# A change to a kernel

A Trainium2 kernel in Tile for eight cores. Each change is traced through the code before it is run; then its result is given, and at the end why.

## The inputs

From the reference program:

~~~python
kernel_name = 'mk_prb_d2_jaxref_r8_1b3f9f'
~~~

The reference program's inputs, by name, type and shape, before any split over the cores:

~~~text
L0_attn_seq: bfloat16 [4, 256, 256]
L0_attn_w_norm: bfloat16 [256]
L0_attn_w_qkv: bfloat16 [256, 6144]
L0_attn_w_out: bfloat16 [2048, 256]
L0_attn_pm: bfloat16 [2, 32, 16, 64]
L0_ffn_weight: bfloat16 [256, 256]
L0_ffn_bias: bfloat16 [256]
L0_ffn_ln_gamma: bfloat16 [256]
L0_ffn_ln_beta: bfloat16 [256]
L1_attn_w_qkv: bfloat16 [2560, 256]
L1_attn_w_o: bfloat16 [256, 2048]
L1_ffn_w_fc: bfloat16 [1024, 256]
L1_ffn_w_proj: bfloat16 [256, 1024]
~~~

## The kernel

This version passes the check below.

~~~python
import contextlib
import numpy as np
import ml_dtypes
from concourse import mybir
import concourse.bass as bass
from concourse.libnrt import PhysicalAddress, get_dma_mask_from_physical, logical_to_physical_core_id
AF = mybir.ActivationFunctionType
ALU = mybir.AluOpType
AX = mybir.AxisListType
BF = mybir.dt.bfloat16
F32 = mybir.dt.float32
EPS32 = float(np.finfo(np.float32).eps)
def input_shard_spec():
    return {
        "L0_attn_seq": (("core_a", "core_b"), None, None),
        "L0_attn_w_out": (("core_a", "core_b", "hbm"), None),
        "L0_attn_pm": (None, ("core_a", "core_b", "hbm"), None, None),
        "L1_attn_w_o": (None, "hbm"),
    }
def _tables():
    i = np.arange(32, dtype=np.float64)
    inv = 1.0 / 10000.0 ** (2.0 * i / 64.0)
    ang = inv[:, None] * np.arange(256, dtype=np.float64)[None, :]
    c, s = np.cos(ang), np.sin(ang)
    J = np.zeros((128, 128))
    for m in range(128):
        J[m + 32 if m % 64 < 32 else m - 32, m] = 1.0 if m % 64 < 32 else -1.0
    t = np.concatenate([np.concatenate([c] * 4, 0), np.concatenate([-s, s, -s, s], 0), np.concatenate([s] * 4, 0), J], 1)
    return np.ascontiguousarray(t.astype(np.float32).astype(ml_dtypes.bfloat16))
def kernel(tc, ins, outs):
    nc = tc.nc
    with (
        tc.sbuf_pool(name="sb", bufs=1) as P,
        tc.sbuf_pool(name="wk", bufs=3) as W,
        tc.psum_pool(name="pbig", bufs=4) as PB,
        tc.psum_pool(name="pmm", bufs=3) as PM,
        tc.psum_pool(name="pfl", bufs=1) as PF,
    ):
        with tc.manual_schedule():
            _body(tc, nc, ins, outs[0], P, W, PB, PM, PF)
def _body(tc, nc, ins, out, P, W, PB, PM, PF):
    V, S, G, T = nc.vector, nc.scalar, nc.gpsimd, nc.tensor
    def bcast(ap, n):
        return ap.unsqueeze(2).to_broadcast([ap.shape[0], ap.shape[1], n])
    def fl(ap):
        n = len(ap.shape)
        return ap.rearrange("p a b -> p (a b)") if n == 3 else ap.rearrange("p a b c -> p (a b c)")
    def mm():
        return PM.tile([128, 512], F32, name="mmps", tag="mmps")
    def mmb():
        return PM.tile([128, 1024], BF, name="mmps", tag="mmps")
    def big():
        return PB.tile([128, 512], F32, name="big", tag="big")
    def bigb():
        return PB.tile([128, 1024], BF, name="big", tag="big")
    def fill(n, cols=512):
        for _ in range(n):
            T.matmul(fps[:, 0:cols], lhsT=ones[:, 0:128], rhs=ones[:, 0:cols], start=True, stop=True)
    ones = P.tile([128, 512], BF, name="ones")
    V.memset(ones[:, 0:128], 1.0)
    V.memset(ones[:, 128:512], 1.0)
    ident = P.tile([128, 128], BF, name="ident")
    G.affine_select(out=ident[:], in_=ones[:, 0:128], pattern=[[-1, 128]], compare_op=ALU.is_equal,
                    fill=0.0, base=0, channel_multiplier=1)
    nident = P.tile([128, 128], BF, name="nident")
    V.tensor_scalar(out=nident[:], in0=ident[:], scalar1=-1.0, scalar2=None, op0=ALU.mult)
    fps = PF.tile([128, 512], F32, name="fps")
    sme = P.tile([128, 8, 20], F32, name="sme")
    sm = P.tile([128, 20], F32, name="sm")
    every = P.tile([128, 2, 8, 256], BF, name="every")
    xs = P.tile([128, 2, 2, 256], BF, name="xs")
    tl = P.tile([128, 2, 256], BF, name="tl")
    tqT = P.tile([128, 2, 256], BF, name="tqT")
    vcol = P.tile([128, 6], F32, name="vcol")
    x = P.tile([128, 2, 256], BF, name="x")
    nc.sync.dma_start(out=x[:], in_=ins["L0_attn_seq"][0].rearrange("(n p) d -> p n d", p=128))
    pm = P.tile([4, 2, 128], BF, name="pm")
    nc.scalar.dma_start(out=pm[:], in_=ins["L0_attn_pm"].rearrange("k (c r) j e -> (k c) r (j e)", r=2)[:, :, 0:128])
    pid = nc.sync.partition_id()
    ph = pid % 2
    l0w = P.tile([128, 2, 256], BF, name="l0w")
    nc.scalar.dma_start(out=l0w[:], in_=ins["L0_ffn_weight"].rearrange("(n p) d -> p n d", p=128))
    wos = P.tile([128, 2, 256], BF, name="wos")
    nc.scalar.dma_start(out=wos[:], in_=ins["L0_attn_w_out"].rearrange("(n p) d -> p n d", p=128))
    wqs = P.tile([128, 2, 256], BF, name="wqs")
    nc.sync.dma_start(out=wqs[:], in_=ins["L0_attn_w_qkv"][:, bass.ds(pid * 256, 256)].rearrange("(n p) o -> p n o", p=128))
    fcs = P.tile([128, 2, 256], BF, name="fcs")
    nc.sync.dma_start(out=fcs[:, 0, :], in_=ins["L1_ffn_w_fc"][bass.ds(pid * 128, 128), :])
    nc.sync.dma_start(out=fcs[:, 1, :].rearrange("p (n c) -> p n c", n=2), in_=ins["L1_ffn_w_proj"][:, bass.ds(pid * 128, 128)].rearrange("(n p) c -> p n c", p=128))
    nc.scalar.preload_act_table_set("gelu_and_others")
    wqkv = ins["L1_attn_w_qkv"]
    wn = P.tile([128, 10, 256], BF, name="wn")
    nc.sync.dma_start(out=wn[:, 8:10, :], in_=wqkv[2048:2560, :].rearrange("(b h p) d -> h p b d", b=2, h=2)[bass.ds(ph, 1)].rearrange("h p b d -> (h p) b d"))
    nc.sync.dma_start(out=wn[:, 0:8, :], in_=wqkv[bass.ds(ph * 1024, 1024), :].rearrange("(n p) d -> p n d", p=128))
    vec = P.tile([6, 128], BF, name="vec")
    hm = P.tile([128, 4], F32, name="hm")
    V.memset(hm[:], -0.5)
    DK = P.tile([128, 2, 4], BF, name="DK")
    V.memset(DK[:], 0.0)
    DV = P.tile([128, 2, 5], BF, name="DV")
    V.memset(DV[:], 0.0)
    onesf = P.tile([128, 128], F32, name="onesf")
    V.memset(onesf[:], 1.0)
    PT = P.tile([41, 256], BF, name="PT")
    V.memset(PT[:], -1.0)
    V.memset(PT[32:41, :], 1.0)
    VA = P.tile([128, 2, 2, 65], BF, name="VA")
    V.memset(VA[:, :, :, 64:65], 1.0)
    hv = nc.vector.partition_id() % 2
    fill(6)
    l0T = mmb()
    for c in range(2):
        for n in range(2):
            T.transpose(l0T[:, c * 256 + n * 128:c * 256 + n * 128 + 128], l0w[:, n, c * 128:(c + 1) * 128], ident[:])
    wtg = P.tile([128, 2, 8, 256], BF, name="wtg")
    stack = contextlib.ExitStack()
    cc = stack.enter_context(tc.collective(replica_groups=[list(range(8))], shared_outs=[sme[:], wtg[:]], sems=3))
    recv = cc.sems
    Bm = P.tile([41, 256], BF, name="Bm")
    vecs = ["L0_attn_w_norm", "L0_ffn_ln_gamma", "L0_ffn_ln_beta"]
    def vload(j):
        G.dma_start(out=vec[2 * j:2 * j + 2, :], in_=ins[vecs[j]].rearrange("(n p) -> n p", p=128))
    for j in range(3):
        vload(j)
    st = P.tile([128, 2, 6], F32, name="st")
    mv = P.tile([128, 2, 2], F32, name="mv")
    for n in range(2):
        V.bn_stats(out=st[:, n, :], in_=x[:, n, :])
    for n in range(2):
        V.bn_aggr(out=mv[:, n, :], in_=st[:, n, :])
    dkv = P.tile([4, 2, 2, 64], BF, name="dkv")
    V.tensor_tensor(out=dkv[:, 0], in0=pm[:, :, 64:128], in1=pm[:, :, 0:64], op=ALU.subtract)
    V.tensor_tensor(out=dkv[:, 1], in0=pm[:, :, 64:128], in1=pm[:, :, 0:64], op=ALU.add)
    rr = P.tile([128, 2, 2], F32, name="rr")
    rw = P.tile([128, 2, 2], F32, name="rw")
    V.tensor_scalar(out=rw[:, 0, :], in0=mv[:, :, 1], scalar1=1.0 + EPS32, scalar2=EPS32 * 1e-5, op0=ALU.mult, op1=ALU.add)
    V.tensor_scalar(out=rw[:, 1, :], in0=mv[:, :, 1], scalar1=1.0 + 1e-5, scalar2=1e-10, op0=ALU.mult, op1=ALU.add)
    G.tensor_tensor(out=rr[:], in0=rw[:], in1=hm[:].rearrange("p (a b) -> p a b", a=2), op=ALU.pow)
    G.dma_start(out=Bm[40:41, :], in_=ins["L0_ffn_bias"].rearrange("(o d) -> o d", o=1))
    dps = bigb()
    for j in range(2):
        T.transpose(dps[:, j * 4:j * 4 + 4], dkv[:, j].rearrange("p a b -> p (a b)"), ident[0:4, 0:4])
    DKf, DVf = fl(DK[:]), fl(DV[:])
    V.tensor_copy(out=DKf[0:64, 0:8:6], in_=dps[0:64, 0:2])
    V.tensor_copy(out=DKf[64:128, 1:8:6], in_=dps[64:128, 0:2])
    V.tensor_copy(out=DVf[0:64, 0:10:7], in_=dps[0:64, 2:4])
    V.tensor_copy(out=DVf[64:128, 1:10:7], in_=dps[64:128, 2:4])
    V.tensor_copy(out=DVf[:, 4:10:5], in_=dps[:, 6:8])
    wqp = bigb()
    for c in range(2):
        for n in range(2):
            T.transpose(wqp[:, c * 256 + n * 128:c * 256 + n * 128 + 128], wqs[:, n, c * 128:(c + 1) * 128], ident[:])
    wqT = P.tile([128, 2, 256], BF, name="wqT")
    V.tensor_copy(out=fl(wqT[:]), in_=wqp[:, 0:512])
    junk = P.tile([128, 512], BF, name="junk")
    lacc = P.tile([128, 1], F32, name="lacc")
    S.activation(out=junk[:], in_=fl(l0w[:]), func=AF.Abs, accum_out=lacc[:])
    for j in range(2):
        S.activation(out=junk[:, 0:256], in_=fcs[:, j, :], func=AF.Abs, accum_out=sm[:, 18 + j:19 + j])
    lps = big()
    T.matmul(lps[:, 0:1], lhsT=onesf[:], rhs=lacc[:], start=True, stop=True)
    vps = bigb()
    T.transpose(vps[:, 0:6], vec[:], ident[0:6, 0:6])
    abp = big()
    for k in range(2):
        for c in range(2):
            T.matmul(abp[:, k * 4:k * 4 + 4], lhsT=wqT[:, c, k * 128:(k + 1) * 128], rhs=DK[:, c, :], start=(c == 0), stop=(c == 1))
    for k in range(2):
        for c in range(2):
            T.matmul(abp[:, 8 + k * 5:13 + k * 5], lhsT=wos[:, c, k * 128:(k + 1) * 128], rhs=DV[:, c, :], start=(c == 0), stop=(c == 1))
    nmr = P.tile([128, 2], F32, name="nmr")
    V.scalar_tensor_tensor(out=nmr[:], in0=mv[:, :, 0], scalar=-1.0, in1=rr[:, 1, :], op0=ALU.mult, op1=ALU.mult)
    V.tensor_scalar(out=xs[:, 0, 0, :], in0=x[:, 0, :], scalar1=mv[:, 0, 0:1], scalar2=rr[:, 0, 0:1], op0=ALU.subtract, op1=ALU.mult)
    lm = P.tile([128, 2], F32, name="lm")
    V.tensor_scalar(out=lm[:, 0:1], in0=lps[:, 0:1], scalar1=0.5 / 65536.0, scalar2=0.5e-5, op0=ALU.mult, op1=ALU.add)
    V.tensor_scalar(out=lm[:, 1:2], in0=lps[:, 0:1], scalar1=-0.5 / 65536.0, scalar2=-0.5e-5, op0=ALU.mult, op1=ALU.add)
    V.tensor_copy(out=vcol[:], in_=vps[:, 0:6])
    V.tensor_copy(out=sm[:, 0:18], in_=abp[:, 0:18])
    V.tensor_scalar(out=xs[:, 0, 1, :], in0=x[:, 1, :], scalar1=mv[:, 1, 0:1], scalar2=rr[:, 0, 1:2], op0=ALU.subtract, op1=ALU.mult)
    cc.remote_dma_broadcast_einops(sme[:], sm[:], remote_sem=recv[0], repeat="R p f -> S p R f")
    cc.wait_inc(recv[0], 16, acquire=[sme[:]])
    tab = P.tile([128, 896], BF, name="tab")
    G.dma_start(out=tab[:], in_=nc.inline_tensor(_tables(), name="ropetab")[:])
    woT = P.tile([128, 8, 256], BF, name="woT")
    for n in range(2):
        S.activation(out=xs[:, 1, n, :], in_=x[:, n, :], func=AF.Identity, scale=rr[:, 1, n:n + 1], bias=nmr[:, n:n + 1])
    tp = mmb()
    for n in range(2):
        for c in range(2):
            T.transpose(tp[:, c * 256 + n * 128:c * 256 + n * 128 + 128], xs[:, 0, n, c * 128:(c + 1) * 128], ident[:])
    tp2 = mmb()
    for n in range(2):
        for c in range(2):
            T.transpose(tp2[:, c * 256 + n * 128:c * 256 + n * 128 + 128], xs[:, 1, n, c * 128:(c + 1) * 128], ident[:])
    xrT = P.tile([128, 2, 128], BF, name="xrT")
    xfT = P.tile([128, 2, 256], BF, name="xfT")
    S.copy(out=xrT[:], in_=tp[:, 0:512].rearrange("p (c t two) -> p c t two", c=2, two=2)[:, :, :, 1])
    V.tensor_scalar(out=fl(tl[:]), in0=l0T[:, 0:512], scalar1=lm[:, 1:2], scalar2=None, op0=ALU.is_lt)
    V.scalar_tensor_tensor(out=fl(tqT[:]), in0=l0T[:, 0:512], scalar=lm[:, 0:1], in1=fl(tl[:]), op0=ALU.is_gt, op1=ALU.subtract)
    for c in range(2):
        S.activation(out=xfT[:, c, :], in_=tp2[:, c * 256:(c + 1) * 256], func=AF.Identity, scale=vcol[:, 2 + c:3 + c], bias=vcol[:, 4 + c:5 + c])
    wT = P.tile([128, 2, 1280], BF, name="wT")
    w2 = bigb()
    for k in range(2):
        for b in range(2):
            T.transpose(w2[:, k * 256 + b * 128:k * 256 + b * 128 + 128], wn[:, 8 + b, k * 128:(k + 1) * 128], ident[:])
    def w0trans(k):
        tile = bigb()
        for b in range(8):
            T.transpose(tile[:, b * 128:(b + 1) * 128], wn[:, b, k * 128:(k + 1) * 128], ident[:])
        return tile
    w0 = [w0trans(0)]
    AB = P.tile([128, 4, 40], BF, name="AB")
    sB = sme[:, :, 8:18].rearrange("p r (k h) -> p k r h", k=2)
    for k in range(2):
        V.tensor_scalar(out=AB[:, k, 0:32].rearrange("p (r h) -> p r h", h=4), in0=sme[:, :, k * 4:k * 4 + 4], scalar1=vcol[:, k:k + 1],
                        scalar2=None, op0=ALU.mult)
    V.tensor_scalar(out=AB[:, 2:4, 0:32].rearrange("p k (r h) -> p k r h", h=4), in0=sB[:, :, :, 0:4], scalar1=0.5, scalar2=None, op0=ALU.mult)
    V.tensor_scalar(out=AB[:, 2:4, 32:40], in0=sB[:, :, :, 4], scalar1=0.5, scalar2=None, op0=ALU.mult)
    dd = big()
    for k in range(2):
        T.matmul(dd[0:32, 0:128], lhsT=AB[:, k, 0:32], rhs=xrT[:, k, :], start=(k == 0), stop=(k == 1))
    S.activation(out=PT[0:32, 1:256:2], in_=dd[0:32, 0:128], func=AF.Tanh, scale=0.0625)
    S.copy(out=wT[:, :, 1024:1280], in_=w2[:, 0:512].rearrange("p (k c) -> p k c", k=2))
    gps = abp[:, 32:48]
    T.matmul(gps.rearrange("p (r s) -> p r s", s=2), lhsT=onesf[:], rhs=sme[:, :, 18:20], start=True, stop=True)
    xps = [mm(), mm()]
    for n in range(2):
        T.matmul(xps[n][:, 0:256], lhsT=ident[:], rhs=x[:, n, :], start=True, stop=False)
    S.copy(out=wT[:, 0, 0:1024], in_=w0[0][:])
    btp = mmb()
    for k in range(2):
        T.transpose(btp[0:40, k * 128:(k + 1) * 128], AB[:, 2 + k, :], ident[:])
    for k in range(2):
        for n in range(2):
            T.matmul(xps[n][:, 0:256], lhsT=xfT[:, k, n * 128:(n + 1) * 128], rhs=tqT[:, k, :], start=False, stop=False)
    gs = P.tile([128, 2], F32, name="gs")
    gam = P.tile([128, 5, 2], F32, name="gam")
    U = 1.0 + EPS32
    TOT = 262144.0
    V.tensor_reduce(out=gs[:], in_=gps.rearrange("p (r s) -> p s r", s=2), axis=AX.X, op=ALU.add)
    V.tensor_scalar(out=gam[:, 1, :], in0=gs[:], scalar1=0.5 / TOT, scalar2=0.5e-6, op0=ALU.mult, op1=ALU.add)
    V.tensor_scalar(out=gam[:, 2, :], in0=gs[:], scalar1=-0.5 / TOT, scalar2=-0.5e-6, op0=ALU.mult, op1=ALU.add)
    V.tensor_scalar(out=gam[:, 3, :], in0=gs[:], scalar1=0.5 * U / TOT, scalar2=0.5e-6 * U, op0=ALU.mult, op1=ALU.add)
    V.tensor_scalar(out=gam[:, 4, :], in0=gs[:], scalar1=-0.5 * U / TOT, scalar2=-0.5e-6 * U, op0=ALU.mult, op1=ALU.add)
    V.tensor_copy(out=Bm[0:40, :], in_=btp[0:40, 0:256])
    for n in range(2):
        T.matmul(xps[n][:, 0:256], lhsT=PT[:, n * 128:(n + 1) * 128], rhs=Bm[:], start=False, stop=True)
    sg = P.tile([128, 2, 2, 256], BF, name="sg")
    sgp = [big(), big()]
    wts = P.tile([128, 2, 256], BF, name="wts")
    def tern(j):
        for i in range(2):
            if j:
                S.activation(out=sg[:, i, j, :], in_=fcs[:, j, :], func=AF.Sign, bias=gam[:, 3 + i, j:j + 1])
            else:
                V.tensor_scalar(out=sg[:, i, j, :], in0=fcs[:, j, :], scalar1=gam[:, 1 + i, j:j + 1], scalar2=None, op0=ALU.is_lt if i else ALU.is_gt)
    def tern_t(j):
        for b in range(2):
            for i in range(2):
                T.matmul(sgp[j][:, b * 128:b * 128 + 128], lhsT=sg[:, i, j, b * 128:(b + 1) * 128], rhs=(nident if i and j == 0 else ident)[:],
                         start=(i == 0), stop=(i == 1))
    x1 = P.tile([128, 2, 256], F32, name="x1")
    wK = P.tile([128, 2, 2, 2, 128], BF, name="wK")
    for k in range(2):
        kw = wT[:, k, 1024:1152].rearrange("p (v e) -> p v e", v=2)
        G.tensor_copy(out=wK[:, k, :, 0, :].rearrange("p v (u e) -> p v u e", u=2),
                      in_=kw.unsqueeze(2).to_broadcast([128, 2, 2, 64]))
        for h in range(2):
            G.tensor_copy(out=wK[:, k, :, 1, :].rearrange("p v (u e) -> p v u e", u=2)[:, :, :, h * 32:h * 32 + 32],
                          in_=kw[:, :, 32 - h * 32:64 - h * 32].unsqueeze(2).to_broadcast([128, 2, 2, 32]))
    st1 = P.tile([128, 2, 6], F32, name="st1")
    mv1 = P.tile([128, 2, 2], F32, name="mv1")
    rv = P.tile([128, 2, 2], F32, name="rv")
    r = P.tile([128, 2, 2], F32, name="r")
    xn = P.tile([128, 2, 256], BF, name="xn")
    xnT = P.tile([128, 2, 256], BF, name="xnT")
    def stats(n):
        V.bn_stats(out=st1[:, n, :], in_=xps[n][:, 0:256])
    def aggr(n):
        V.bn_aggr(out=mv1[:, n, :], in_=st1[:, n, :])
        V.tensor_scalar(out=rv[:, 0, n:n + 1], in0=mv1[:, n, 1:2], scalar1=1e-5, scalar2=None, op0=ALU.add)
        G.tensor_tensor(out=r[:, 0, n:n + 1], in0=rv[:, 0, n:n + 1], in1=hm[:, 0:1], op=ALU.pow)
    def norm(n):
        V.tensor_scalar(out=xn[:, n, :], in0=x1[:, n, :], scalar1=mv1[:, n, 0:1], scalar2=r[:, 0, n:n + 1],
                        op0=ALU.subtract, op1=ALU.mult)
    def normT(n):
        xnp = mmb()
        for c in range(2):
            T.transpose(xnp[:, c * 128:c * 128 + 128], xn[:, n, c * 128:(c + 1) * 128], ident[:])
        V.tensor_copy(out=xnT[:, :, n * 128:(n + 1) * 128], in_=xnp[:, 0:256].rearrange("p (c t) -> p c t", c=2))
    kp = P.tile([128, 2, 2, 256], BF, name="kp")
    qp = P.tile([128, 2, 8, 256], BF, name="qp")
    kabs = [P.tile([128, 2, 2, 128], BF, name=f"kab{t}") for t in range(2)]
    krs = [P.tile([128, 2, 2, 128], BF, name=f"kr{t}") for t in range(2)]
    qes = [P.tile([128, 8, 128], BF, name=f"qe{t}") for t in range(2)]
    def pe_k(t):
        tk = slice(t * 128, (t + 1) * 128)
        ps = mm() if t else big()
        for ab in range(2):
            for v in range(2):
                o = ps[:, ab * 256 + v * 128:ab * 256 + v * 128 + 128]
                for k in range(2):
                    T.matmul(o, lhsT=wK[:, k, v, ab, :], rhs=xnT[:, k, tk], start=(k == 0), stop=(k == 1))
        if t:
            return ps[:].rearrange("p (a v t) -> p a v t", a=2, v=2)
        S.copy(out=kabs[t][:].rearrange("p a b c -> p (a b c)"), in_=ps[:])
        return kabs[t][:]
    def dve_k(t, kab, mid=None):
        tk = slice(t * 128, (t + 1) * 128)
        tv = tab[:, 0:512].rearrange("p (a t) -> p a t", a=2)[:, :, tk]
        V.tensor_tensor(out=krs[t][:], in0=kab, in1=tv.unsqueeze(2).to_broadcast([128, 2, 2, 128]), op=ALU.mult)
        if mid:
            mid()
        V.tensor_tensor(out=kp[:, 0, :, tk], in0=krs[t][:, 0], in1=krs[t][:, 1], op=ALU.add)
    def pe_j(t, on_act=True):
        tk = slice(t * 128, (t + 1) * 128)
        ps = mm()
        T.matmul(ps[:, 0:256].rearrange("p (v t) -> p v t", v=2), lhsT=tab[:, 768:896], rhs=kp[:, 0, :, tk], start=True, stop=True)
        (S.copy if on_act else V.tensor_copy)(out=kp[:, 1, :, tk], in_=ps[:, 0:256].rearrange("p (v t) -> p v t", v=2))
    def pe_v(t, on_act):
        tk = slice(t * 128, (t + 1) * 128)
        ps = mm()
        for k in range(2):
            T.matmul(ps[:, 0:128], lhsT=xnT[:, k, tk], rhs=wT[:, k, 1152:1280], start=(k == 0), stop=(k == 1))
        (S.copy if on_act else V.tensor_copy)(out=VA[:, t, :, 0:64], in_=ps[:, 0:128].rearrange("p (v e) -> p v e", v=2))
    q1late = []
    def q1ev():
        q1late.pop()()
    def pe_q(t, h):
        tk = slice(t * 128, (t + 1) * 128)
        ps = mm() if t > h else big()
        for c in range(4 * h, 4 * h + 4):
            for k in range(2):
                T.matmul(ps[:, (c % 4) * 128:(c % 4) * 128 + 128], lhsT=wT[:, k, c * 128:(c + 1) * 128], rhs=xnT[:, k, tk],
                         start=(k == 0), stop=(k == 1))
        if (t, h) == (1, 0):
            return ps[:].rearrange("p (c t) -> p c t", c=4)
        def ev():
            S.copy(out=qes[t][:, 4 * h:4 * h + 4, :].rearrange("p a b -> p (a b)"), in_=ps[:])
        if t:
            q1late.append(ev)
        else:
            ev()
        return qes[t][:, 4 * h:4 * h + 4, :]
    def dve_q(t, h, q):
        tk = slice(t * 128, (t + 1) * 128)
        for j in range(2):
            tv = tab[:, j * 512 + t * 128:j * 512 + t * 128 + 128].unsqueeze(1).to_broadcast([128, 4, 128])
            (G if t and h else V).tensor_tensor(out=qp[:, j, 4 * h:4 * h + 4, tk], in0=q, in1=tv, op=ALU.mult)
    QC = float((128.0 - 1e-6) / 128.0)
    def clipmax(i, name):
        g = P.tile([128, 3], F32, name=name)
        V.tensor_reduce(out=g[:, 0:1], in_=i, axis=AX.X, op=ALU.max, apply_absolute_value=True)
        return g
    def clip(o, i, g):
        V.tensor_scalar(out=g[:, 1:2], in0=g[:, 0:1], scalar1=QC, scalar2=None, op0=ALU.mult)
        V.tensor_scalar(out=g[:, 2:3], in0=g[:, 0:1], scalar1=-QC, scalar2=None, op0=ALU.mult)
        V.tensor_scalar(out=o, in0=i, scalar1=g[:, 1:2], scalar2=g[:, 2:3], op0=ALU.min, op1=ALU.max)
    xo = P.tile([128, 256], BF, name="xo")
    xc = P.tile([128, 256], BF, name="xc")
    fsc = P.tile([128, 1], F32, name="fsc")
    tern(0)
    tern_t(0)
    S.copy(out=wts[:, 0, :], in_=sgp[0][:, 0:256])
    w0.append(w0trans(1))
    fill(1)
    stats(0)
    aggr(0)
    S.copy(out=x1[:, 0, :], in_=xps[0][:, 0:256])
    stats(1)
    cc.remote_dma_broadcast_einops(wtg[:, 0], wts[:, 0], remote_sem=recv[1], repeat="R p f -> S p R f")
    aggr(1)
    S.copy(out=x1[:, 1, :], in_=xps[1][:, 0:256])
    S.copy(out=wT[:, 1, 0:1024], in_=w0[1][:])
    tern(1)
    norm(0)
    V.tensor_scalar(out=xo[:], in0=x1[:, bass.ds(hv, 1), :].rearrange("p a b -> p (a b)"),
                    scalar1=mv1[:, bass.ds(hv, 1), 0:1].rearrange("p a b -> p (a b)"),
                    scalar2=None, op0=ALU.subtract)
    V.tensor_scalar(out=rv[:, 1, :], in0=mv1[:, :, 1], scalar1=1.0 + 1e-6, scalar2=1e-11, op0=ALU.mult, op1=ALU.add)
    G.tensor_tensor(out=r[:, 1, :], in0=rv[:, 1, :], in1=hm[:, 0:2], op=ALU.pow)
    G.memset(every[:], 0.0)
    gx = clipmax(xo[:], "gx")
    normT(0)
    clip(xc[:], xo[:], gx)
    k0 = pe_k(0)
    tern_t(1)
    tpo = mmb()
    for c in range(2):
        T.transpose(tpo[:, c * 128:(c + 1) * 128], xc[:, c * 128:(c + 1) * 128], ident[:])
    norm(1)
    S.activation(out=wts[:, 1, :], in_=sgp[1][:, 0:256], func=AF.Copy, scale=0.5)
    cc.remote_dma_broadcast_einops(wtg[:, 1], wts[:, 1], remote_sem=recv[2], repeat="R p f -> S p R f")
    q0a = pe_q(0, 0)
    xoT = P.tile([128, 2, 128], BF, name="xoT")
    V.tensor_copy(out=fl(xoT[:]), in_=tpo[:, 0:256])
    V.tensor_scalar(out=gam[:, 0, :], in0=gs[:], scalar1=1.0 / TOT, scalar2=None, op0=ALU.mult)
    V.scalar_tensor_tensor(out=fsc[:], in0=r[:, 1, bass.ds(hv, 1)], scalar=1.0, in1=gam[:, 0, 0:1], op0=ALU.mult, op1=ALU.mult)
    dve_k(0, k0)
    hg = P.tile([128, 1024], BF, name="hg")
    hst = P.tile([128, 2, 6], F32, name="hst")
    hmv = P.tile([128, 2], F32, name="hmv")
    hv2 = P.tile([128, 1], F32, name="hv2")
    hr = P.tile([128, 1], F32, name="hr")
    hps2 = [mm(), mm()]
    cc.wait_inc(recv[1], 16, acquire=[wtg[:, 0]])
    for j in range(2):
        for k in range(2):
            T.matmul(hps2[j][:].rearrange("p (r o) -> p r o", r=4), lhsT=xoT[:, k, :], rhs=wtg[:, 0, 4 * j:4 * j + 4, k * 128:(k + 1) * 128],
                     start=(k == 0), stop=(k == 1))
        S.activation(out=hg[:, j * 512:(j + 1) * 512], in_=hps2[j][:], func=AF.Gelu, scale=fsc[:])
    cc.wait_inc(recv[2], 16, acquire=[wtg[:, 1]])
    stack.close()
    nc.sync.dma_start_transpose(out=woT[:], in_=ins["L1_attn_w_o"][:, :])
    normT(1)
    q0b = pe_q(0, 1)
    dve_q(0, 0, q0a)
    for j in range(2):
        V.bn_stats(out=hst[:, j, :], in_=hg[:, j * 512:(j + 1) * 512])
    pe_j(0)
    q1b = pe_q(1, 1)
    q1ev()
    q1a = pe_q(1, 0)
    k1 = pe_k(1)
    nc.scalar.preload_act_table_set("exp_and_others")
    dve_q(0, 1, q0b)
    dve_q(1, 0, q1a)
    dve_k(1, k1, lambda: V.bn_aggr(out=hmv[:], in_=hst[:].rearrange("p a b -> p (a b)")))
    dve_q(1, 1, q1b)
    at = P.tile([128, 2, 16, 64], BF, name="at")
    atT = P.tile([128, 2, 8, 128], BF, name="atT")
    rcs = P.tile([128, 2, 16], F32, name="rcs")
    pk = {}
    def scores(kt, qt, kv):
        p = P.tile([128, 2, 4, 128], BF, name=f"pk{kt}{qt}{kv}")
        pk[kt, qt, kv] = p
        pss = [big(), big()]
        for j in range(2):
            for par in range(2):
                T.matmul(pss[par][:].rearrange("p (c q) -> p c q", c=4), lhsT=kp[64 * par:64 * par + 64, j, kv, kt * 128:kt * 128 + 128],
                         rhs=qp[64 * par:64 * par + 64, j, 4 * kv:4 * kv + 4, qt * 128:qt * 128 + 128],
                         start=(j == 0), stop=(j == 1))
        for par in range(2):
            S.activation(out=p[:, par].rearrange("p c q -> p (c q)"), in_=pss[par][:], func=AF.Exp, scale=0.125)
        if kt == qt:
            G.affine_select(out=p[:].rearrange("p a c q -> p (a c) q"), in_=p[:].rearrange("p a c q -> p (a c) q"),
                            pattern=[[0, 8], [1, 128]], compare_op=ALU.is_ge, fill=0.0, base=0, channel_multiplier=-1)
    def av(qt, kv, mid=None):
        avs = []
        for half in range(2):
            a = big() if qt else mm()
            avs.append(a[:, 0:260].rearrange("p (j e) -> p j e", j=4))
            for j in range(4):
                ch, par = 2 * half + j // 2, j % 2
                for kt in range(qt + 1):
                    T.matmul(avs[half][:, j, :], lhsT=pk[kt, qt, kv][:, par, ch, :], rhs=VA[:, kt, kv, :], start=(kt == 0), stop=(kt == qt))
            h0 = kv * 8 + half * 4
            V.reciprocal(out=rcs[:, qt, h0:h0 + 4], in_=avs[half][:, :, 64])
        for half in range(2):
            h0 = kv * 8 + half * 4
            V.tensor_tensor(out=at[:, qt, h0:h0 + 4, :], in0=avs[half][:, :, 0:64], in1=bcast(rcs[:, qt, h0:h0 + 4], 64), op=ALU.mult)
            if mid and half == 0:
                mid()
    def attr(qt, kv, on_act=True):
        tps = mmb()
        for c in range(4):
            h0 = kv * 8 + 2 * c
            T.transpose(tps[:, c * 128:(c + 1) * 128], at[:, qt, h0:h0 + 2, :].rearrange("p a b -> p (a b)"), ident[:])
        (S.copy if on_act else V.tensor_copy)(out=atT[:, qt, 4 * kv:4 * kv + 4, :].rearrange("p a b -> p (a b)"), in_=tps[:, 0:512])
    hx = P.tile([128, 1024], BF, name="hx")
    hc = P.tile([128, 1024], BF, name="hc")
    hT = P.tile([128, 8, 128], BF, name="hT")
    psc = P.tile([128, 1], F32, name="psc")
    def wo_mm(ops, qt, kv):
        for c in range(4 * kv, 4 * kv + 4):
            T.matmul(ops[:, 0:256], lhsT=atT[:, qt, c, :], rhs=woT[:, c, :], start=(c == 0), stop=(c == 7))
    def combine(ops, qt):
        V.scalar_tensor_tensor(out=every[:, qt, 0, :], in0=x1[:, qt, :], scalar=0.5, in1=ops[:, 0:256], op0=ALU.mult, op1=ALU.add)
    def arms(qt):
        for arm in tc.SwitchCoreId([mybir.EngineType.Pool], n=128):
            rank = arm.logical % 8
            src = logical_to_physical_core_id(arm.logical, 0)
            dst = logical_to_physical_core_id(arm.logical - rank, 0)
            pa = PhysicalAddress.from_phys(dst, node_id=0)
            if rank:
                cc.remote_dma(every[:, qt, rank, :], every[:, qt, 0, :], remote_sem=cc.sems[qt * (1 + rank // 4)], pid=pa.pnc,
                              routing_id=pa.rid, dma_engine_mask=get_dma_mask_from_physical(src, dst))
            else:
                inc = [bin(get_dma_mask_from_physical(logical_to_physical_core_id(arm.logical + k, 0), src)).count("1") for k in range(8)]
                if qt == 0:
                    cc.wait_entry_barrier(synchronizes=[every[:]])
                    cc.wait_inc(cc.sems[0], sum(inc[1:]), acquire=[every[:, 0]])
                else:
                    cc.wait_inc(cc.sems[1], sum(inc[1:4]), acquire=[every[:, 1, 0:4]])
                    cc.wait_inc(cc.sems[2], sum(inc[4:]), acquire=[every[:, 1, 4:8]])
    EN = [mybir.EngineType.Pool, mybir.EngineType.PE, mybir.EngineType.Activation, mybir.EngineType.DVE]
    rok = P.tile([128, 2, 2, 16], BF, name="rok")
    good = P.tile([1, 2], mybir.dt.int32, name="good")
    def guard_a(qt):
        G.tensor_scalar(out=rok[:, qt, 0], in0=rcs[:, qt], scalar1=1e-30, scalar2=None, op0=ALU.is_ge)
        G.tensor_scalar(out=rok[:, qt, 1], in0=rcs[:, qt], scalar1=1e25, scalar2=None, op0=ALU.is_le)
    def guard_b(qt):
        cps = mm()
        T.matmul(cps[0:1, 0:32], lhsT=ones[:, 0:1], rhs=rok[:, qt].rearrange("p a b -> p (a b)"), start=True, stop=True)
        with nc.allow_low_precision(reason='a count of at most 4096'):
            V.tensor_reduce(out=good[:, qt:qt + 1], in_=cps[0:1, 0:32], axis=AX.X, op=ALU.add)
    def guard_c(qt):
        ok = nc.values_load(good[0:1, qt:qt + 1], engines=EN, min_val=0, max_val=4096)
        with tc.If(ok != 4096):
            redo(qt)
    def redo(qt):
        nk = 128 * (qt + 1)
        for h in range(16):
            c, par = h // 2, h % 2
            kv = c // 4
            ps = big()
            for j in range(2):
                T.matmul(ps[:, 0:nk], lhsT=qp[64 * par:64 * par + 64, j, c, qt * 128:qt * 128 + 128],
                         rhs=kp[64 * par:64 * par + 64, j, kv, 0:nk], start=(j == 0), stop=(j == 1))
            sc = W.tile([128, 256], F32, name="sc")
            V.tensor_copy(out=sc[:, 0:nk], in_=ps[:, 0:nk])
            G.affine_select(out=sc[:, 0:nk], in_=sc[:, 0:nk], pattern=[[-1, nk]], compare_op=ALU.is_ge, fill=-3e38,
                            base=128 * qt, channel_multiplier=1)
            mx = W.tile([128, 3], F32, name="mx")
            V.tensor_reduce(out=mx[:, 0:1], in_=sc[:, 0:nk], axis=AX.X, op=ALU.max)
            V.tensor_scalar(out=sc[:, 0:nk], in0=sc[:, 0:nk], scalar1=mx[:, 0:1], scalar2=None, op0=ALU.subtract)
            pe = W.tile([128, 256], BF, name="pe")
            S.activation(out=pe[:, 0:nk], in_=sc[:, 0:nk], func=AF.Exp, scale=0.125, accum_out=mx[:, 1:2])
            V.reciprocal(out=mx[:, 2:3], in_=mx[:, 1:2])
            pn = W.tile([128, 256], BF, name="pn")
            V.tensor_scalar(out=pn[:, 0:nk], in0=pe[:, 0:nk], scalar1=mx[:, 2:3], scalar2=None, op0=ALU.mult)
            tps = mmb()
            for kt in range(qt + 1):
                T.transpose(tps[:, kt * 128:(kt + 1) * 128], pn[:, kt * 128:(kt + 1) * 128], ident[:])
            pT = W.tile([128, 256], BF, name="pT")
            V.tensor_copy(out=pT[:, 0:nk], in_=tps[:, 0:nk])
            ops = big()
            for kt in range(qt + 1):
                T.matmul(ops[:, 0:64], lhsT=pT[:, kt * 128:(kt + 1) * 128], rhs=VA[:, kt, kv, 0:64], start=(kt == 0), stop=(kt == qt))
            V.tensor_copy(out=at[:, qt, h, :], in_=ops[:, 0:64])
        for kv in range(2):
            attr(qt, kv)
        ops = big()
        for kv in range(2):
            wo_mm(ops, qt, kv)
        combine(ops, qt)
    scores(0, 0, 0)
    scores(0, 0, 1)
    pe_v(0, True)
    fill(2)
    scores(0, 1, 0)
    V.tensor_scalar(out=hx[:], in0=hg[:], scalar1=hmv[:, 0:1], scalar2=None, op0=ALU.subtract)
    V.tensor_scalar(out=hv2[:], in0=hmv[:, 1:2], scalar1=1e-6, scalar2=None, op0=ALU.add)
    G.tensor_tensor(out=hr[:], in0=hv2[:], in1=hm[:, 0:1], op=ALU.pow)
    cc = stack.enter_context(tc.collective(replica_groups=[list(range(8))], shared_outs=[every[:]], sems=3))
    pe_j(1, False)
    gh = clipmax(hx[:], "gh")
    clip(hc[:], hx[:], gh)
    av(0, 0)
    scores(1, 1, 0)
    pe_v(1, True)
    V.scalar_tensor_tensor(out=psc[:], in0=hr[:], scalar=2.0, in1=gam[:, 0, 1:2], op0=ALU.mult, op1=ALU.mult)
    scores(1, 1, 1)
    hps = mmb()
    for c in range(8):
        T.transpose(hps[:, c * 128:(c + 1) * 128], hc[:, c * 128:(c + 1) * 128], ident[:])
    V.tensor_copy(out=fl(hT[:]), in_=hps[:])
    av(0, 1)
    guard_a(0)
    scores(0, 1, 1)
    av(1, 0)
    attr(0, 0)
    attr(0, 1)
    pps = mm()
    for c in range(8):
        T.matmul(pps[:, 0:256], lhsT=hT[:, c, :], rhs=wtg[:, 1, c, :], start=(c == 0), stop=(c == 7))
    own = x1[:, bass.ds(hv, 1), :].rearrange("p a b -> p (a b)")
    V.scalar_tensor_tensor(out=own, in0=pps[:, 0:256], scalar=psc[:], in1=own, op0=ALU.mult, op1=ALU.add)
    guard_b(0)
    av(1, 1)
    guard_a(1)
    attr(1, 0)
    ops0 = mm()
    wo_mm(ops0, 0, 0)
    wo_mm(ops0, 0, 1)
    combine(ops0, 0)
    guard_c(0)
    arms(0)
    ops1 = big()
    wo_mm(ops1, 1, 0)
    for i in range(2):
        tps = mmb()
        for c in range(2):
            h0 = 8 + 4 * i + 2 * c
            T.transpose(tps[:, c * 128:(c + 1) * 128], at[:, 1, h0:h0 + 2, :].rearrange("p a b -> p (a b)"), ident[:])
        (V.tensor_copy if i else S.copy)(out=atT[:, 1, 4 + 2 * i:6 + 2 * i, :].rearrange("p a b -> p (a b)"), in_=tps[:, 0:256])
    guard_b(1)
    for c in range(4, 8):
        T.matmul(ops1[:, 0:256], lhsT=atT[:, 1, c, :], rhs=woT[:, c, :], start=False, stop=(c == 7))
    fin = P.tile([128, 2, 4, 256], BF, name="fin")
    ev = every[:].rearrange("p q (b h) f -> p q b h f", h=2)
    combine(ops1, 1)
    guard_c(1)
    V.tensor_tensor(out=fin[:, 0], in0=ev[:, 0, :, 0, :], in1=ev[:, 0, :, 1, :], op=ALU.add)
    nc.sync.dma_start(out=out[:, 0:128, :].rearrange("b p d -> p b d"), in_=fin[:, 0])
    arms(1)
    stack.close()
    for i in range(2):
        V.tensor_tensor(out=fin[:, 1, 2 * i:2 * i + 2, :], in0=ev[:, 1, 2 * i:2 * i + 2, 0, :], in1=ev[:, 1, 2 * i:2 * i + 2, 1, :], op=ALU.add)
        (nc.sync if i else nc.scalar).dma_start(out=out[2 * i:2 * i + 2, 128:256, :].rearrange("b p d -> p b d"), in_=fin[:, 1, 2 * i:2 * i + 2])
~~~

## The check

Each version is built for the chip and then run in the instruction-level simulator with its race detector on. The run must end, and the outputs must be finite and agree with the reference within bounds. A version can fail by a data race, a semaphore race, a deadlock, NaN or inf, wrong values, a read of memory that it has not written, or a refusal by the build. The simulator fills memory that was never written with NaN and refuses most reads of bytes that still belong to an earlier tile. Tile gives a tile its slot at its first write; tiles of one tag take their slots in the order in which the code first writes them, while other ready work may be reordered; a deadlock over slots is found when the kernel is built.

## Change 1, to the kernel above

~~~diff
--- before.py
+++ after.py
@@ -514,12 +514,11 @@
         for h in range(16):
             c, par = h // 2, h % 2
             kv = c // 4
-            ps = big()
             for j in range(2):
-                T.matmul(ps[:, 0:nk], lhsT=qp[64 * par:64 * par + 64, j, c, qt * 128:qt * 128 + 128],
+                T.matmul(fps[:, 0:nk], lhsT=qp[64 * par:64 * par + 64, j, c, qt * 128:qt * 128 + 128],
                          rhs=kp[64 * par:64 * par + 64, j, kv, 0:nk], start=(j == 0), stop=(j == 1))
             sc = W.tile([128, 256], F32, name="sc")
-            V.tensor_copy(out=sc[:, 0:nk], in_=ps[:, 0:nk])
+            V.tensor_copy(out=sc[:, 0:nk], in_=fps[:, 0:nk])
             G.affine_select(out=sc[:, 0:nk], in_=sc[:, 0:nk], pattern=[[-1, nk]], compare_op=ALU.is_ge, fill=-3e38,
                             base=128 * qt, channel_multiplier=1)
             mx = W.tile([128, 3], F32, name="mx")
@@ -530,21 +529,20 @@
             V.reciprocal(out=mx[:, 2:3], in_=mx[:, 1:2])
             pn = W.tile([128, 256], BF, name="pn")
             V.tensor_scalar(out=pn[:, 0:nk], in0=pe[:, 0:nk], scalar1=mx[:, 2:3], scalar2=None, op0=ALU.mult)
-            tps = mmb()
             for kt in range(qt + 1):
-                T.transpose(tps[:, kt * 128:(kt + 1) * 128], pn[:, kt * 128:(kt + 1) * 128], ident[:])
+                T.matmul(fps[:, kt * 128:(kt + 1) * 128], lhsT=pn[:, kt * 128:(kt + 1) * 128], rhs=ident[:], start=True, stop=True)
             pT = W.tile([128, 256], BF, name="pT")
-            V.tensor_copy(out=pT[:, 0:nk], in_=tps[:, 0:nk])
-            ops = big()
+            V.tensor_copy(out=pT[:, 0:nk], in_=fps[:, 0:nk])
             for kt in range(qt + 1):
-                T.matmul(ops[:, 0:64], lhsT=pT[:, kt * 128:(kt + 1) * 128], rhs=VA[:, kt, kv, 0:64], start=(kt == 0), stop=(kt == qt))
-            V.tensor_copy(out=at[:, qt, h, :], in_=ops[:, 0:64])
-        for kv in range(2):
-            attr(qt, kv)
-        ops = big()
-        for kv in range(2):
-            wo_mm(ops, qt, kv)
-        combine(ops, qt)
+                T.matmul(fps[:, 256:320], lhsT=pT[:, kt * 128:(kt + 1) * 128], rhs=VA[:, kt, kv, 0:64], start=(kt == 0), stop=(kt == qt))
+            V.tensor_copy(out=at[:, qt, h, :], in_=fps[:, 256:320])
+        for c in range(8):
+            T.matmul(fps[:, 0:128], lhsT=at[:, qt, 2 * c:2 * c + 2, :].rearrange("p a b -> p (a b)"), rhs=ident[:], start=True, stop=True)
+            V.tensor_copy(out=atT[:, qt, c, :], in_=fps[:, 0:128])
+        if qt:
+            wo_mm(fps, qt, 0)
+            wo_mm(fps, qt, 1)
+            combine(fps, qt)
     scores(0, 0, 0)
     scores(0, 0, 1)
     pe_v(0, True)
@@ -562,42 +560,41 @@
     pe_v(1, True)
     V.scalar_tensor_tensor(out=psc[:], in0=hr[:], scalar=2.0, in1=gam[:, 0, 1:2], op0=ALU.mult, op1=ALU.mult)
     scores(1, 1, 1)
+    scores(0, 1, 1)
     hps = mmb()
     for c in range(8):
         T.transpose(hps[:, c * 128:(c + 1) * 128], hc[:, c * 128:(c + 1) * 128], ident[:])
     V.tensor_copy(out=fl(hT[:]), in_=hps[:])
     av(0, 1)
     guard_a(0)
-    scores(0, 1, 1)
     av(1, 0)
     attr(0, 0)
     attr(0, 1)
+    guard_b(0)
     pps = mm()
     for c in range(8):
         T.matmul(pps[:, 0:256], lhsT=hT[:, c, :], rhs=wtg[:, 1, c, :], start=(c == 0), stop=(c == 7))
+    guard_c(0)
     own = x1[:, bass.ds(hv, 1), :].rearrange("p a b -> p (a b)")
     V.scalar_tensor_tensor(out=own, in0=pps[:, 0:256], scalar=psc[:], in1=own, op0=ALU.mult, op1=ALU.add)
-    guard_b(0)
     av(1, 1)
     guard_a(1)
     attr(1, 0)
     ops0 = mm()
     wo_mm(ops0, 0, 0)
-    wo_mm(ops0, 0, 1)
-    combine(ops0, 0)
-    guard_c(0)
-    arms(0)
-    ops1 = big()
-    wo_mm(ops1, 1, 0)
     for i in range(2):
         tps = mmb()
         for c in range(2):
             h0 = 8 + 4 * i + 2 * c
             T.transpose(tps[:, c * 128:(c + 1) * 128], at[:, 1, h0:h0 + 2, :].rearrange("p a b -> p (a b)"), ident[:])
         (V.tensor_copy if i else S.copy)(out=atT[:, 1, 4 + 2 * i:6 + 2 * i, :].rearrange("p a b -> p (a b)"), in_=tps[:, 0:256])
+    wo_mm(ops0, 0, 1)
+    combine(ops0, 0)
+    arms(0)
+    ops1 = big()
+    wo_mm(ops1, 1, 0)
     guard_b(1)
-    for c in range(4, 8):
-        T.matmul(ops1[:, 0:256], lhsT=atT[:, 1, c, :], rhs=woT[:, c, :], start=False, stop=(c == 7))
+    wo_mm(ops1, 1, 1)
     fin = P.tile([128, 2, 4, 256], BF, name="fin")
     ev = every[:].rearrange("p q (b h) f -> p q b h f", h=2)
     combine(ops1, 1)
~~~

### Trace

1. The hunks, in order.
 - `redo`, scores: `ps = big()` goes. Matmul and copy use `fps[:, 0:nk]`, the single `pfl` bank.
 - `redo`, transpose and AV: `mmb()` and `big()` go. `pn` is transposed by a matmul with `ident` into `fps`; AV goes to `fps[:, 256:320]`.
 - `redo`, tail: `attr` becomes eight matmuls plus `V.tensor_copy` into `atT[:, qt, c, :]`. `wo_mm` and `combine` run only for `qt` = 1, on `fps`.
 - `scores(0, 1, 1)` moves before `hps`, touching tag `big`.
 - `guard_b(0)` moves before `pps`, and `guard_c(0)` sits between the `pps` matmuls and their read.
 - Tail: the two `tps` blocks move between the halves of `wo_mm(ops0, ...)`; `combine(ops0, 0)` and `arms(0)` follow them.
 - The literal loop over c = 4..7 becomes `wo_mm(ops1, 1, 1)`.

2. Scores in `redo`. `fps` is [128, 512] F32, 2048 bytes, one bank. With `qt` = 0, nk = 128; with `qt` = 1, nk = 256. For h = 0, c = 0 and par = 0, the operands start at partition 0; for h = 15, c = 7, par = 1 and kv = 1, both start at 64. The j = 0 matmul starts the group and j = 1 adds. Is anything still live in `fps`? Its only other writer is `fill`, whose last call `fill(2)` comes well before, and nothing reads that result. No live data is lost.

3. Transpose by matmul. `lhsT=pn[:, kt*128:...]` and `ident` are BF in SBUF, and the output is F32 in PSUM, which is legal. The result is `pn.T @ I`, the transpose, exact for bf16 values. At `qt` = 1 the kt = 1 matmul has `start=True` in the bank holding kt = 0. Does that erase the first block? The Trainium skill's PSUM page says the first matmul clears the bits over the bank, not the data; neither block accumulates further, so both survive until the copy to `pT`.

4. AV at columns 256:320. For `qt` = 1 the group is kt = 0 (start) and kt = 1 (add), with no other start in the bank between them. The copy to `pT` must finish before `lhsT=pT` is read, so it is ordered ahead. The next head writes `fps[:, 0:nk]` after the V copy of 256:320: different columns, same bank. Could PE and V collide? Accesses to one bank by two engines within one tensor are serialised by Tile, and `fps` is one tensor.

5. Tail of `redo`. Trip c = 0 takes heads 0 and 1, c = 3 heads 6 and 7, c = 7 heads 14 and 15, each 128 contiguous columns of `at`. This matches the layout `attr` makes: h0 = kv*8 + 2c lands at index 4*kv + c. The `fps[:, 0:128]` overwrite on the next trip waits for the V copy. For `qt` = 0 the output projection is omitted: is it done elsewhere? `wo_mm(ops0, 0, 0)`, `wo_mm(ops0, 0, 1)` and `combine(ops0, 0)` now come after `guard_c(0)`, so they read repaired `atT`. For `qt` = 1, `combine(ops1, 1)` precedes `guard_c(1)`, and `redo(1)` redoes `wo_mm` and `combine` itself. Both cases are complete.

6. Early `scores(0, 1, 1)`. It reads `kp[..., 1, 0:128]` and `qp[:, :, 4:8, 128:256]`; the latter is written by `dve_q(1, 1, q1b)`, earlier in the text. `kt != qt`, so no mask is added on Pool. Order of `big`: scores(1,1,0) two, scores(1,1,1) two, scores(0,1,1) two, av(1,0) two. `av(0, 1)` uses `mm`, so this order equals the earlier one. The reused slots are those of scores(1,1,0), released by its Exp on S, which comes earlier in S's stream. No cycle forms.

7. Tag `mmps`, three slots, from `hps`: hps(a), av(0,1)(b, c), attr00(a), attr01(b), cps0(c), pps(a), attr10(b), ops0(c), tps0(a), tps1(b), then cps1.
 - cps0 takes c from the second half of av(0,1), read by V in that call.
 - pps takes a from attr00, read by S.
 - ops0 takes c from cps0, read by the reduction in `guard_b(0)`.
 - tps0 takes a from pps, read by the `own` update on V, written before it.
 - tps1 takes b from attr10, read by S.
 - cps1 takes the slot of tps0 or tps1, read by the copies on S and V, which precede `guard_b(1)`.
 Every release is by an instruction earlier in its engine's stream, so none waits on a later one.

8. `guard_c(0)` with `pps` open. Might the `If` body need a slot that `pps` holds? The body now requests no PSUM tile; its W tiles have tags of their own. `pps` is written before the block and read after it, and the body touches neither `pps` nor `x1` at `qt` = 0. Engines in the body are PE, DVE, ACT (`S.activation`) and Pool, all in `EN`. `good[:, 0:1]` is written by `guard_b(0)` before its load. `rok[:, 0]` is written by `guard_a(0)`, after `av(0, 0)` and `av(0, 1)` have filled all 16 columns of `rcs[:, 0]`. A healthy run counts 128 * 32 = 4096, so the branch is skipped.

9. Is any data needed by `redo(0)` unwritten at the earlier place? It reads `qp`, `kp`, `VA[:, 0]`, `ident`; `pe_v(0, True)` and the ones column precede. `at` and `atT` for `qt` = 0 are rewritten after `attr(0, *)` read and wrote them; those are tracked dependencies.

10. Tail order. `ops0` is opened by c = 0..3, interrupted by transposes in slots a and b, other banks, then continued by c = 4..7, so its bits stand. `at[:, 1, 8:16]` is written by `av(1, 1)` before those transposes. `ops1` gets c = 0..3, then `guard_b(1)` in an `mmps` bank, then c = 4..7 with `start=(c == 0)` false and stop at 7: identical to the removed loop. `ops1` takes a `big` slot after av(1,1).

11. Collective. `arms(0)` follows `combine(ops0, 0)`, which writes `every[:, 0, 0]`, and still precedes `combine(ops1, 1)`. The sends read completed data; waits and counts in `arms` are untouched. The `own` update on V precedes both combines, so `x1` holds the FFN term.

12. Weighing. The riskiest new access is the reuse of the single bank `fps` throughout `redo`, along with `pps` left open across the `If`. The first closes because `fill(2)` is the last other use and the tracked reads order each phase; the second because the body allocates no `mmps` or `big` tile. No fault was found, so the forecast is that it passes.

Verdict before the run: it passes the check (chance of passing: 88 in 100).

### Result

The version passed the check.

## Why change 1 passed

A near version deadlocked:

~~~text
concourse.bass_interp.DeadlockException: Deadlock detected!
Tile mmps_701 (needed by I-684, BassTileConditionalBlock from kernel.py::510) is waiting for a slot of tag 'mmps' (without tag= or offset=, a tile's tag is its name) of pool 'pmm' (bufs=3); only 1 of that tag's slots is held (by mmps_662), but this control-flow block can't start until as many are free as its body uses.
If the tiles on a line above must be live at the same time, raise bufs= for their tag or give some of them another tag.
Core 0, ins I-1065, InstTensorScalarPtr from kernel.py::582 deadlocked waiting for instruction I-684, BassTileConditionalBlock from kernel.py::510 to start in instruction I-1065
[cut]
~~~

From that version to this one (the hunks that bear on the fault; one other is left out):

~~~diff
--- before.py
+++ after.py
@@ -531,20 +530,18 @@
             pn = W.tile([128, 256], BF, name="pn")
             V.tensor_scalar(out=pn[:, 0:nk], in0=pe[:, 0:nk], scalar1=mx[:, 2:3], scalar2=None, op0=ALU.mult)
-            tps = mmb()
             for kt in range(qt + 1):
-                T.transpose(tps[:, kt * 128:(kt + 1) * 128], pn[:, kt * 128:(kt + 1) * 128], ident[:])
+                T.matmul(fps[:, kt * 128:(kt + 1) * 128], lhsT=pn[:, kt * 128:(kt + 1) * 128], rhs=ident[:], start=True, stop=True)
             pT = W.tile([128, 256], BF, name="pT")
-            V.tensor_copy(out=pT[:, 0:nk], in_=tps[:, 0:nk])
-            ops = big()
+            V.tensor_copy(out=pT[:, 0:nk], in_=fps[:, 0:nk])
             for kt in range(qt + 1):
-                T.matmul(ops[:, 0:64], lhsT=pT[:, kt * 128:(kt + 1) * 128], rhs=VA[:, kt, kv, 0:64], start=(kt == 0), stop=(kt == qt))
-            V.tensor_copy(out=at[:, qt, h, :], in_=ops[:, 0:64])
-        for kv in range(2):
-            attr(qt, kv)
+                T.matmul(fps[:, 256:320], lhsT=pT[:, kt * 128:(kt + 1) * 128], rhs=VA[:, kt, kv, 0:64], start=(kt == 0), stop=(kt == qt))
+            V.tensor_copy(out=at[:, qt, h, :], in_=fps[:, 256:320])
+        for c in range(8):
+            T.matmul(fps[:, 0:128], lhsT=at[:, qt, 2 * c:2 * c + 2, :].rearrange("p a b -> p (a b)"), rhs=ident[:], start=True, stop=True)
+            V.tensor_copy(out=atT[:, qt, c, :], in_=fps[:, 0:128])
         if qt:
-            ops = big()
-            for kv in range(2):
-                wo_mm(ops, qt, kv)
-            combine(ops, qt)
+            wo_mm(fps, qt, 0)
+            wo_mm(fps, qt, 1)
+            combine(fps, qt)
     scores(0, 0, 0)
     scores(0, 0, 1)
~~~

The place most likely to break is `guard_c(0)`, which now stands between the `pps` matmuls and the `own` update that reads `pps`. Across the conditional block `pps` keeps one of the three `mmps` slots.

The rule comes from the message: a control-flow block "can't start until as many are free as its body uses". In the near version the body asked for tiles of that tag through `tps = mmb()` and `attr(qt, kv)`. The block waited for slots while one was held by `mmps_662`. The instruction reported as waiting for the block is an `InstTensorScalarPtr` on line 582, which by the line numbers of the printed hunks is the `own` `scalar_tensor_tensor` that reads `pps`. The block needed the slot and the slot's reader came after the block, so neither could start.

In the passing version every PSUM result of `redo` goes to `fps`, as in `T.matmul(fps[:, kt * 128:(kt + 1) * 128], lhsT=pn[...]`, and the body requests no `mmps` or `big` tile. An open `pps` therefore cannot hold the block back. The reuse of `fps` loses nothing: `fill(2)` is its last outside use, scores are copied to `sc` before the transpose overwrites them, and AV sits in columns 256:320. Values inside `redo` were probably not exercised, as a count of 4096 skips it.

On a chip. No chip run of this version is shown, and a pass in the simulator leaves that open.

The trace in hindsight. The forecast was right. Step 8 decided it, naming `pps` held across the `If` and a body without PSUM tiles.

Step 10 holds too: `wo_mm(ops1, 1, 1)` issues the same four matmuls as the removed loop.

The result settles the doubts over slots, the early `scores(0, 1, 1)` and the tail order on the run path. The arithmetic of `redo` in steps 2 to 5 rests on reading the code; whether the branch was taken is not printed.

To carry over. When a conditional block is moved between a PSUM tile's write and its last read, check whether the body requests tiles of that tag, since by the message the block waits for all the slots its body uses before it starts.
